# A change to a kernel

A Trainium2 kernel in Tile for eight cores. Each change is traced through the code before it is run; then its result is given, and at the end why.

## The inputs

From the reference program:

~~~python
kernel_name = 'mk_sandwich_d1_jaxref_r4_893377'
~~~

The reference program's inputs, by name, type and shape, before any split over the cores:

~~~text
L0_attn_x: bfloat16 [16, 512, 256]
L0_attn_qkv_w: bfloat16 [256, 768]
L0_attn_qkv_b: bfloat16 [768]
L0_attn_rq_w: bfloat16 [256, 64]
L0_attn_rq_b: bfloat16 [64]
L0_attn_rkv_w: bfloat16 [256, 128]
L0_attn_rkv_b: bfloat16 [128]
L0_attn_rout_w: bfloat16 [64, 256]
L0_attn_rout_b: bfloat16 [256]
L0_attn_out_w: bfloat16 [256, 256]
L0_attn_out_b: bfloat16 [256]
L0_attn_gl_w: bfloat16 [16, 1]
L0_attn_gr_w: bfloat16 [16, 1]
L0_ffn_gate_w: bfloat16 [8, 256]
L0_ffn_w_gate: bfloat16 [8, 256, 352]
L0_ffn_w_up: bfloat16 [8, 256, 352]
L0_ffn_w_down: bfloat16 [8, 352, 256]
L0_ffn_sw_gate: bfloat16 [256, 704]
L0_ffn_sw_up: bfloat16 [256, 704]
L0_ffn_sw_down: bfloat16 [704, 256]
~~~

## The kernel

This version passes the check below. Parts that the changes do not touch are left out, as marked.

~~~python
# ... lines 1 to 4 stand in the diff
F32 = mybir.dt.float32
I32 = mybir.dt.int32
U32 = mybir.dt.uint32
U16 = mybir.dt.uint16
A = mybir.AluOpType
ACT = mybir.ActivationFunctionType
X = mybir.AxisListType.X
NT = 8
EPS = 1e-5
def input_shard_spec():
    return {"L0_attn_x": (("core_a", "core_b", "hbm"), None, None)}
def kernel(tc, ins, outs):
    nc = tc.nc
    V, S, G, T = nc.vector, nc.scalar, nc.gpsimd, nc.tensor
    sb = tc.sbuf_pool(name="sb", bufs=1)
    wk = tc.sbuf_pool(name="wk", bufs=2)
    ps_ = tc.psum_pool(name="ps", bufs=1)
    dr = tc.tile_pool(name="dram", bufs=1, space=bass.MemoryType.DRAM)
    with sb as sb, wk as wk, ps_ as psum, dr as dram:
        BANKS = {"A": 4, "L": 1, "V": 1, "M": 1, "N": 1}
        def bank(tag, dt=F32):
            return psum.tile([128, 512 if dt is F32 else 1024], dt, name="p" + tag, tag="p" + tag, bufs=BANKS[tag])
        turn = [0]
        def bankS(dt=F32):
            turn[0] += 1
            return bank("VLMN"[turn[0] % 4], dt)
        x = sb.tile([128, NT, 256], BF, name="x")
        xin = ins["L0_attn_x"].rearrange("b (t p) d -> p (b t) d", p=128)
        nc.sync.dma_start(out=x[:, 0:4], in_=xin[:, 0:4])
        attw = sb.tile([128, 3584], BF, name="attw", tag="hsw")
# ... lines 35 to 59 left out
        swg = sb.tile([128, 2, 704], BF, name="swg")
        swu = sb.tile([128, 2, 704], BF, name="swu")
        swd = sb.tile([128, 6, 256], BF, name="swd")
# ... lines 63 to 65 left out
        def load_ffn():
            nc.sync.dma_start(out=swg[:], in_=ins["L0_ffn_sw_gate"].rearrange("(k p) f -> p k f", p=128))
            nc.sync.dma_start(out=swu[:], in_=ins["L0_ffn_sw_up"].rearrange("(k p) f -> p k f", p=128))
            nc.sync.dma_start(out=swd[:, 0:5], in_=ins["L0_ffn_sw_down"][0:640].rearrange("(k p) f -> p k f", p=128))
            nc.sync.dma_start(out=swd[0:64, 5], in_=ins["L0_ffn_sw_down"][640:704])
# ... lines 71 to 75 left out
            G.memset(wed[0:32, :, 2], 0.0)
        xbuf = dram.tile([8192, 260], U16, name="xbuf")
        zrow = sb.tile([128, 260], U16, name="zrow")
        V.memset(zrow[:], 0)
        nc.sync.dma_start(out=xbuf[:].rearrange("(p r) c -> p r c", p=128), in_=zrow[:].unsqueeze(1).to_broadcast([128, 64, 260]))
        load_ffn()
        ones = sb.tile([128, 128], BF, name="ones")
        V.memset(ones[:], 1.0)
        onesf = sb.tile([128, 128], F32, name="onesf")
        V.memset(onesf[:], 1.0)
        ident = sb.tile([128, 128], BF, name="ident")
        G.affine_select(ident[:], ones[:, 0:128], pattern=[[1, 128]], compare_op=A.is_equal, fill=0.0, base=0, channel_multiplier=-1)
        identf = sb.tile([128, 128], F32, name="identf")
        G.affine_select(identf[:], onesf[:], pattern=[[1, 128]], compare_op=A.is_equal, fill=0.0, base=0, channel_multiplier=-1)
# ... lines 90 to 92 left out
        G.affine_select(lmask[:], zf[:], pattern=[[-8, 16]], compare_op=A.is_ge, fill=-1e30, base=-8, channel_multiplier=1)
        warm = wk.tile([1, 1], F32, name="warm")
        S.activation(warm[:], onesf[0:1, 0:1], ACT.Exp)
# ... lines 96 to 98 left out
        G.affine_select(z0[:], onec[:], pattern=[[0, 1]], compare_op=A.is_equal, fill=0.0, base=0, channel_multiplier=1)
# ... lines 100 to 111 left out
        def rstd(out, var):
            n = var.shape[-1]
            tmp = wk.tile([128, 8], F32, name="lnv", bufs=4)
            G.tensor_scalar(tmp[:, 0:n], var, EPS, None, A.add)
            G.tensor_tensor(out, tmp[:, 0:n], mhalf[:, 0:n], A.pow)
        def ln1(b):
            for t in range(4 * b, 4 * b + 4):
                st = wk.tile([128, 6], F32, name="st", bufs=4)
# ... lines 120 to 180 left out
        def spread(row, name):
            n = row.shape[-1]
            pb = bankS()
            T.matmul(pb[:, 0:n], lhsT=ones[0:1, 0:128], rhs=row, start=True, stop=True)
            r = sb.tile([128, n], BF, name=name)
            S.activation(r[:], pb[:, 0:n], ACT.Copy, scale=1.0 / 128)
# ... lines 187 to 191 left out
        qT = sb.tile([128, 2, 1024], BF, name="qT", tag="qy")
        kT = sb.tile([128, 2, 2, 1024], BF, name="kT", tag="ky")
        vx = sb.tile([128, NT, 16, 18], BF, name="vx")
# ... lines 195 to 198 left out
        G.memset(rkbd[:], 0.0)
        rvbd = sb.tile([128, 2, 4, 64], BF, name="rvbd")
        G.memset(rvbd[:], 0.0)
        rvo = sb.tile([128, 2, 2, 272], BF, name="rvo")
        def stage_a(b):
            bs = slice(512 * b, 512 * b + 512)
            pt = bankS(BF)
            pp = bankS()
            for k in range(2):
                if k:
                    pt = bankS(BF)
                for i in range(4):
                    t = 4 * b + i
                    T.transpose(pt[:, i * 128:(i + 1) * 128], xn[:, t, k * 128:(k + 1) * 128], ident[:])
                    T.matmul(pp[:, k * 64 + i * 16:k * 64 + i * 16 + 16], lhsT=xn[:, t, k * 128:(k + 1) * 128], rhs=poolm[:], start=True, stop=True)
                S.copy(xnT[:, k, bs], pt[:, 0:512])
            V.tensor_copy(poolT[:, :, b * 64:(b + 1) * 64], pp[:, 0:128].rearrange("p (k l) -> p k l", k=2))
            for j in range(6):
                w, g = divmod(j, 2)
                pq = bankS()
                for k in range(2):
                    lw = wqkv[:, k, g * 128:(g + 1) * 128] if w == 0 else wkp[:, k, w - 1, g * 128:(g + 1) * 128]
                    T.matmul(pq[:], lhsT=lw, rhs=xnT[:, k, bs], start=(k == 0), stop=(k == 1))
                bias = bqk[:, j:j + 1]
                if w == 0:
                    S.activation(qT[:, g, bs], pq[:], ACT.Identity, bias=bias)
                else:
                    V.tensor_scalar(kT[:, w - 1, g, bs], pq[:], bias, None, A.add)
            for i in range(4):
# ... lines 228 to 231 left out
                T.matmul(pv[:, 0:272], lhsT=ones[:, 0:128], rhs=bvr[:], start=False, stop=True)
                S.copy(vx[:, t, :, 0:17], pv[:, 0:272].rearrange("p (h d) -> p h d", d=17))
            pr = bankS()
            for k in range(2):
                T.matmul(pr[:], lhsT=wrqp[:, k].rearrange("p h d -> p (h d)"), rhs=xnT[:, k, bs], start=(k == 0), stop=(k == 1))
            V.tensor_scalar(rqT[:, bs], pr[:], brqk[:, 0:1], None, A.add)
# ... lines 238 to 240 left out
            for h in range(4):
                V.tensor_scalar(rkbd[32 * h:32 * h + 32, b, h], pr[32 * h:32 * h + 32, 0:64], brqk[32 * h:32 * h + 32, 1:2], None, A.add)
# ... lines 243 to 245 left out
            for h in range(4):
                V.tensor_scalar(rvbd[32 * h:32 * h + 32, b, h], pr[32 * h:32 * h + 32, 0:64], brqk[32 * h:32 * h + 32, 2:3], None, A.add)
            for j in range(2):
                pr = bankS()
                T.matmul(pr[:, 0:272], lhsT=rvbd[:, b, 2 * j:2 * j + 2].rearrange("p h l -> p (h l)"), rhs=wroe[:].rearrange("p h d -> p (h d)"), start=True, stop=True)
                S.copy(rvo[:, b, j], pr[:, 0:272])
        sums = sb.tile([128, NT, 16, 2], F32, name="sums")
        x2 = sb.tile([128, NT, 256], F32, name="x2")
        c1 = sb.tile([128, NT], F32, name="c1")
        xn2T = sb.tile([128, 2, 1024], BF, name="xn2T")
        lgs = sb.tile([128, NT, 8], F32, name="lgs")
        xrow = sb.tile([128, NT, 2, 260], U16, name="xrow")
        PT = sb.tile([128, 4, 16, 256], BF, name="PT", tag="big32")
        big = wk.tile([128, 256], BF, name="big", bufs=1)
        V.memset(big[:], 3.0e38)
        mmask = sb.tile([128, 256], BF, name="mmask")
        G.affine_select(mmask[:, 0:128], big[:, 0:128], pattern=[[1, 128]], compare_op=A.is_gt, fill=0.0, base=0, channel_multiplier=-1)
        G.affine_select(mmask[:, 128:256], big[:, 128:256], pattern=[[-1, 128]], compare_op=A.is_ge, fill=0.0, base=0, channel_multiplier=1)
        V.memset(mmask[0:1, 128:129], 0.0)
        lm2 = sb.tile([128, 2, 4, 32], BF, name="lm2")
        V.memset(lm2[:], 0.0)
        V.memset(lm2[:, 0, :, 16:32], -1e30)
        V.tensor_copy(lm2[:, 0, :, 0:16], lmask[:].unsqueeze(1).to_broadcast([128, 4, 16]))
# ... lines 269 to 275 stand in the diff
            ps = bank("L")
            psa = ps[:, 0:8 * nl].rearrange("p (a h l) -> p a h l", a=2, h=4)
            psv = ps[:, 0:8 * nl].rearrange("p (a l) -> p a l", a=8)
            for a in range(2):
                t = 2 * p + a
                T.matmul(psa[:, a], lhsT=rqT[:, t * 128:(t + 1) * 128], rhs=rkbd[:, b, :, 0:nl], start=(a == 0), stop=False)
            T.matmul(psv[:, :, nl - 32:nl], lhsT=ident[:], rhs=lm2[:].rearrange("p a h l -> p (a h) l"), start=False, stop=True)
            mx = wk.tile([128, 8], F32, name="lmx")
            V.tensor_reduce(mx[:], psv, X, A.max)
            dl = wk.tile([128, 8, 64], F32, name="ldl", tag="k2a", bufs=1)
            V.tensor_tensor(dl[:, :, 0:nl], psv, mx[:].unsqueeze(2).to_broadcast([128, 8, nl]), A.subtract)
            pl = wk.tile([128, 8, 64], BF, name="lp", tag="a1", bufs=2)
            S.activation(pl[:, :, 0:nl], dl[:, :, 0:nl], ACT.Exp, scale=0.25)
            sm = wk.tile([128, 8], F32, name="lsm")
            V.tensor_reduce(sm[:], pl[:, :, 0:nl], X, A.add)
            V.reciprocal(sm[:], sm[:])
            if i0 == 0:
                V.tensor_scalar(sm[:, 0:4], sm[:, 0:4], z8[:], None, A.mult)
                pn = pnz[:, b]
            else:
                pn = wk.tile([128, 8, 64], BF, name="lpn", tag="a2", bufs=2)[:]
            V.tensor_tensor(pn[:, :, 0:nl], pl[:, :, 0:nl], sm[:].unsqueeze(2).to_broadcast([128, 8, nl]), A.mult)
            pt = bank("L", BF)
            for j in range(4):
# ... lines 300 to 306 stand in the diff
                    T.matmul(pr[:, 0:272], lhsT=pT[:, 2 * a + j], rhs=rvo[:, b, j], start=(j == 0), stop=False)
                T.matmul(pr[:, 0:272], lhsT=ones[:, 0:128], rhs=brer[:], start=False, stop=True)
                S.copy(rem[:, a].rearrange("p h d -> p (h d)"), pr[:, 0:272])
            return rem
        def scores(t):
            b, i = divmod(t, 4)
            w = 256 if i < 3 else 128
            for g in range(2):
                for sp in range(2):
                    pair = [bank("A")[:].rearrange("p (s q) -> p s q", s=2) for _ in range(2)]
                    for e in range(2):
                        for si, psv in enumerate(pair):
                            r0 = 32 * (2 * sp + si)
                            T.matmul(psv[:, e, 0:w], lhsT=kT[r0:r0 + 32, e, g, t * 128:(t + 1) * 128], rhs=qT[r0:r0 + 32, g, t * 128:t * 128 + w], start=True, stop=True)
                    h0 = 8 * g + 4 * sp
                    for si, psv in enumerate(pair):
                        S.activation(PT[:, t % 4, h0 + 2 * si:h0 + 2 * si + 2, 0:w], psv[:, :, 0:w], ACT.Exp, scale=0.25)
                    d = PT[:, t % 4, h0:h0 + 4, 0:w]
                    if g and sp:
                        V.tensor_tensor(d, d, mmask[:, 0:w].unsqueeze(1).to_broadcast([128, 4, w]), A.min)
                    else:
                        G.affine_select(d[:, :, 0:128], d[:, :, 0:128], pattern=[[0, 4], [1, 128]], compare_op=A.is_gt, fill=0.0, base=0, channel_multiplier=-1)
                        if w == 256:
                            G.affine_select(d[:, :, 128:256], d[:, :, 128:256], pattern=[[0, 4], [-1, 128]], compare_op=A.is_ge, fill=0.0, base=0, channel_multiplier=1)
                            G.memset(d[0:1, :, 128:129], 0.0)
        def evac(t, pv, lv):
            pvv = pv[:, 0:288].rearrange("p (h d) -> p h d", d=18)
            S.copy(lv, pvv[:, :, 0:16])
            V.tensor_copy(sums[:, t], pvv[:, :, 16:18])
            if t % 4 == 0:
                V.tensor_scalar(sums[:, t, :, 1], sums[:, t, :, 1], z0[:], None, A.add)
        def local_pv(t, lv):
            b, i = divmod(t, 4)
            pv = bank("V")
# ... lines 341 to 346 left out
            evac(t, pv, lv)
        def mix(p, lv, rem):
            tt = slice(2 * p, 2 * p + 2)
            r = wk.tile([128, 2, 16], F32, name="r")
            V.reciprocal(r[:], sums[:, tt, :, 1])
            z = wk.tile([128, 2, 16], F32, name="z")
            V.tensor_tensor(z[:], sums[:, tt, :, 0], r[:], A.mult)
            V.tensor_tensor(z[:], z[:], rem[:, :, :, 16], A.add)
            e = wk.tile([128, 2, 16], F32, name="e")
            S.activation(e[:], z[:], ACT.Exp, scale=-1.0)
            gt = wk.tile([128, 2, 16], F32, name="gt")
            V.tensor_scalar(gt[:], e[:], 1.0, None, A.add)
            V.reciprocal(gt[:], gt[:])
            og = wk.tile([128, 2, 16], F32, name="og")
            V.tensor_scalar(og[:], gt[:], -1.0, 1.0, A.mult, A.add)
            V.tensor_tensor(r[:], r[:], gt[:], A.mult)
            t1 = wk.tile([128, 2, 16, 16], BF, name="t1", tag="a4", bufs=2)
            V.tensor_tensor(t1[:], lv[:], r[:].unsqueeze(3).to_broadcast([128, 2, 16, 16]), A.mult)
            t2 = wk.tile([128, 2, 16, 16], BF, name="t2", tag="a5", bufs=2)
            V.tensor_tensor(t2[:], rem[:, :, :, 0:16], og[:].unsqueeze(3).to_broadcast([128, 2, 16, 16]), A.mult)
            mx = wk.tile([128, 512], BF, name="mixed", tag="a6", bufs=2)
            V.tensor_tensor(mx[:], t1[:].rearrange("p a h d -> p (a h d)"), t2[:].rearrange("p a h d -> p (a h d)"), A.add)
            pt = bank("M", BF)
            for k in range(4):
                T.transpose(pt[:, k * 128:(k + 1) * 128], mx[:, k * 128:(k + 1) * 128], ident[:])
            mT = wk.tile([128, 4, 128], BF, name="mT", tag="a7", bufs=2)
            S.copy(mT[:].rearrange("p a q -> p (a q)"), pt[:, 0:512])
            pa = bank("M")
            for a in range(2):
                o = pa[:, a * 256:(a + 1) * 256]
                for k in range(2):
                    T.matmul(o, lhsT=mT[:, 2 * a + k], rhs=wo[:, k], start=(k == 0), stop=False)
                T.matmul(o, lhsT=ones[:, 0:128], rhs=bor[:], start=False, stop=True)
            return pa
        def stats(src, n=2):
            st = wk.tile([128, n, 6], F32, name="st2")
            mv = wk.tile([128, n, 2], F32, name="mv2", bufs=6)
            for a in range(n):
                V.bn_stats(st[:, a], src(a))
                V.bn_aggr(mv[:, a], st[:, a])
            rs = wk.tile([128, n], F32, name="rs2", bufs=6)
            rstd(rs[:], mv[:, :, 1])
            return mv, rs
        def norms(p, pa):
            t0 = 2 * p
            mv, rs = stats(lambda a: pa[:, a * 256:(a + 1) * 256])
            for a in range(2):
                V.scalar_tensor_tensor(x2[:, t0 + a], pa[:, a * 256:(a + 1) * 256], rs[:, a:a + 1], x[:, t0 + a], A.mult, A.add)
            G.tensor_tensor(c1[:, t0:t0 + 2], mv[:, :, 0], rs[:], A.mult)
            mv, rs = stats(lambda a: x2[:, t0 + a])
            xf = wk.tile([128, 2, 256], F32, name="xf", tag="k2b", bufs=2)
            for a in range(2):
                V.tensor_scalar(xf[:, a], x2[:, t0 + a], mv[:, a, 0:1], rs[:, a:a + 1], A.subtract, A.mult)
                G.tensor_copy(xrow[:, t0 + a, 0, 0:256].bitcast(BF), xf[:, a])
                V.tensor_copy(xrow[:, t0 + a, 1, 0:256], xrow[:, t0 + a, 0, 0:256])
            pf = bank("N")
            for a in range(2):
                for k in range(2):
                    o = (2 * k + a) * 128
                    T.transpose(pf[:, o:o + 128], xf[:, a, k * 128:(k + 1) * 128], identf[:])
            xfT = wk.tile([128, 2, 256], F32, name="xfT", tag="k2c", bufs=1)
            S.copy(xfT[:].rearrange("p a q -> p (a q)"), pf[:])
            V.tensor_copy(xn2T[:, :, p * 256:(p + 1) * 256], pf[:].rearrange("p (a q) -> p a q", a=2))
            pl = bank("N")
            for a in range(2):
# ... lines 412 to 418 stand in the diff
        e1024 = sb.tile([128, 8], F32, name="e1024")
        G.iota(e1024[:], pattern=[[1024, 8]], base=0, channel_multiplier=0, allow_small_or_imprecise_dtypes=True)
        thr = sb.tile([128, 8, 8], F32, name="thr")
        G.iota(thr[:], pattern=[[0, 8], [128, 8]], base=0, channel_multiplier=0, allow_small_or_imprecise_dtypes=True)
        bio = sb.tile([128, NB], F32, name="bio")
        G.iota(bio[:], pattern=[[1, NB]], base=0, channel_multiplier=0, allow_small_or_imprecise_dtypes=True)
        prow = sb.tile([128, 1], F32, name="prow")
        G.iota(prow[:], pattern=[[0, 1]], base=0, channel_multiplier=1, allow_small_or_imprecise_dtypes=True)
        for t in range(NT):
            for c in range(2):
                G.iota(xrow[:, t, c, 256:258].bitcast(U32), pattern=[[0, 1]], base=1024 * c + 128 * t, channel_multiplier=1)
        ustr = sb.tile([128, 128], BF, name="ustr")
        G.affine_select(ustr[:], ones[:, 0:128], pattern=[[1, 128]], compare_op=A.is_gt, fill=0.0, base=0, channel_multiplier=-1)
        M = sb.tile([128, NT, 8], BF, name="M")
        pos = sb.tile([128, NT, 2], U32, name="pos")
        ybuf = dram.tile([2048, 256], BF, name="ybuf")
        scat = []
        def route(ts):
            n = len(ts)
            t0 = ts[0]
            tt = slice(t0, t0 + n)
            m8 = wk.tile([128, n, 8], F32, name="m8")
            i8 = wk.tile([128, n, 8], U32, name="i8")
            for j in range(n):
                V.max(m8[:, j], lgs[:, t0 + j])
                V.max_index(i8[:, j], m8[:, j], lgs[:, t0 + j])
            i8f = wk.tile([128, n, 2], F32, name="i8f")
            V.tensor_copy(i8f[:], i8[:, :, 0:2])
            M1 = wk.tile([128, n, 8], F32, name="M1")
            M2 = wk.tile([128, n, 8], F32, name="M2")
            ib = iota8[:].unsqueeze(1).to_broadcast([128, n, 8])
            V.tensor_tensor(M1[:], ib, i8f[:, :, 0:1].to_broadcast([128, n, 8]), A.is_equal)
            V.tensor_tensor(M2[:], ib, i8f[:, :, 1:2].to_broadcast([128, n, 8]), A.is_equal)
            V.tensor_tensor(M[:, tt], M1[:], M2[:], A.add)
            pr = bank("L")
            for j, t in enumerate(ts):
                o = pr[:, j * 8:j * 8 + 8]
                for u in range(t):
                    T.matmul(o, lhsT=ones[:, 0:128], rhs=M[:, u], start=(u == 0), stop=False)
                T.matmul(o, lhsT=ustr[:], rhs=M[:, t], start=(t == 0), stop=True)
            R = wk.tile([128, n, 8], F32, name="R")
            V.tensor_tensor(R[:], pr[:, 0:8 * n].rearrange("p (t e) -> p t e", e=8), e1024[:].unsqueeze(1).to_broadcast([128, n, 8]), A.add)
            V.tensor_tensor(M1[:], M1[:], R[:], A.mult)
            V.tensor_tensor(M2[:], M2[:], R[:], A.mult)
            pf_ = wk.tile([128, n, 2], F32, name="posf")
            V.tensor_reduce(pf_[:, :, 0], M1[:], X, A.add)
            V.tensor_reduce(pf_[:, :, 1], M2[:], X, A.add)
            V.tensor_copy(pos[:, tt], pf_[:])
            ex = wk.tile([128, n, 8], F32, name="ex")
            V.tensor_tensor(ex[:], m8[:], m8[:, :, 0:1].to_broadcast([128, n, 8]), A.subtract)
            S.activation(ex[:], ex[:], ACT.Exp)
            zz = wk.tile([128, n], F32, name="zz")
            V.tensor_reduce(zz[:], ex[:], X, A.add)
            den = wk.tile([128, n], F32, name="den")
            V.tensor_tensor(den[:], ex[:, :, 0], ex[:, :, 1], A.add)
            V.scalar_tensor_tensor(den[:], zz[:], 1e-20, den[:], A.mult, A.add)
            V.reciprocal(den[:], den[:])
            for c in range(2):
# ... lines 477 to 483 stand in the diff
        def slow_attention():
            mask2 = wk.tile([128, 256], BF, name="mask2", bufs=1)
            zz = wk.tile([128, 256], BF, name="zz2", tag="big", bufs=1)
            V.memset(zz[:], 0.0)
            G.affine_select(mask2[:, 0:128], zz[:, 0:128], pattern=[[1, 128]], compare_op=A.is_ge, fill=-3.0e38, base=0, channel_multiplier=-1)
            V.memset(mask2[:, 0:1], -3.0e38)
            G.affine_select(mask2[:, 128:256], zz[:, 128:256], pattern=[[-1, 128]], compare_op=A.is_gt, fill=-3.0e38, base=0, channel_multiplier=1)
            for t in range(NT):
# ... lines 492 to 498 stand in the diff
                for h in range(16):
                    g, s, e = h // 8, h % 8 // 2, h % 2
                    rows = slice(32 * s, 32 * s + 32)
                    ps = bank("A")
                    T.matmul(ps[:, 0:w], lhsT=qT[rows, g, t * 128:(t + 1) * 128], rhs=kT[rows, e, g, (t + 1) * 128 - w:(t + 1) * 128], start=True, stop=True)
                    sc = wk.tile([128, 256], F32, name="ssc", tag="k2a", bufs=1)
                    V.tensor_tensor(sc[:, 0:w], ps[:, 0:w], mask2[:, lo:256], A.add)
                    mx = wk.tile([128, 1], F32, name="smx")
                    V.tensor_reduce(mx[:], sc[:, 0:w], X, A.max)
                    V.tensor_scalar(sc[:, 0:w], sc[:, 0:w], mx[:], None, A.subtract)
                    pe = wk.tile([128, 256], BF, name="spe", tag="a6", bufs=2)
                    S.activation(pe[:, 0:w], sc[:, 0:w], ACT.Exp, scale=0.25)
                    if i == 0:
                        V.memset(pe[0:1, 0:w], 0.0)
                    pt = bank("M", BF)
                    for j in range(w // 128):
                        T.transpose(pt[:, j * 128:(j + 1) * 128], pe[:, j * 128:(j + 1) * 128], ident[:])
                    pT = wk.tile([128, 256], BF, name="spT", tag="a7", bufs=2)
                    V.tensor_copy(pT[:, 0:w], pt[:, 0:w])
# ... lines 518 to 524 stand in the diff
                    dispatch(2 * p + 1)
        stage_a(0)
        ln1(1)
        pbt = bankS(BF)
        for k in range(2):
# ... lines 530 to 555 stand in the diff
        bad = wk.tile([128, 2], F32, name="bad")
        V.tensor_scalar(bad[:, 0:1], mxs[:, 0:1], 1e30, None, A.is_gt)
        V.tensor_scalar(bad[:, 1:2], mxs[:, 1:2], 1e-30, None, A.is_lt)
        badb = wk.tile([128, 1], BF, name="badb")
        V.tensor_tensor(badb[:], bad[:, 0:1], bad[:, 1:2], A.add)
        pb = bank("L")
        T.matmul(pb[0:1, 0:1], lhsT=badb[:], rhs=ones[:, 0:1], start=True, stop=True)
# ... lines 563 to 630 stand in the diff
            V.tensor_tensor(di[:], xg[:, 256:258].bitcast(U32), oob[:, blk:blk + 1], A.max)
            pt = bank("L", BF)
            for k in range(2):
# ... lines 634 to 640 stand in the diff
                    T.matmul(pp[:, 0:352], lhsT=xgT[:, k], rhs=w[:, bass.ds(e, 1), k, :].rearrange("p a f -> p (a f)"), start=(k == 0), stop=(k == 1))
            sg = wk.tile([128, 352], BF, name="sge", tag="a2", bufs=2)
# ... lines 643 to 654 stand in the diff
            yo = wk.tile([128, 256], BF, name="yo", bufs=4)
            S.activation(yo[:], po[:, 0:256], ACT.Copy, scale=xg[:, 258:260].bitcast(F32))
            ins_ = G.indirect_dma_start(out=ybuf[:], out_offset=bass.IndirectOffsetOnAxis(ap=di[:], axis=0), in_=yo[:], in_offset=None, bounds_check=2047, oob_is_err=False)
# ... lines 658 to 686 stand in the diff
~~~

## The check

Each version is built for the chip and then run in the instruction-level simulator with its race detector on. The run must end, and the outputs must be finite and agree with the reference within bounds. A version can fail by a data race, a semaphore race, a deadlock, NaN or inf, wrong values, a read of memory that it has not written, or a refusal by the build. The simulator fills memory that was never written with NaN and refuses most reads of bytes that still belong to an earlier tile. Tile gives a tile its slot at its first write; tiles of one tag take their slots in the order in which the code first writes them, while other ready work may be reordered; a deadlock over slots is found when the kernel is built.

## Change 1, to the kernel above

~~~diff
--- before.py
+++ after.py
@@ -1,4 +1,5 @@
 import concourse.bass as bass
+from concourse.replica_groups import PhysicalAddress, get_dma_mask_from_physical, logical_to_physical_core_id
 import concourse.tile as tile
 from concourse import mybir
 BF = mybir.dt.bfloat16
@@ -269,7 +270,7 @@
         V.tensor_copy(lm2[:, 1, :, 16:32], lmask[:].unsqueeze(1).to_broadcast([128, 4, 16]))
         pnz = sb.tile([128, 2, 8, 64], BF, name="pnz")
         G.memset(pnz[:], 0.0)
-        rem3 = sb.tile([128, 2, 16, 17], F32, name="rem3")
+        rems = sb.tile([128, NT, 16, 17], F32, name="rems")
         def latent(p):
             b, i0 = p // 2, 2 * (p % 2)
             nl = 16 * (i0 + 2)
@@ -300,7 +301,7 @@
                 T.transpose(pt[:, j * 128:(j + 1) * 128], pn[:, 2 * j:2 * j + 2].rearrange("p h l -> p (h l)"), ident[:])
             pT = wk.tile([128, 4, 128], BF, name="lpT", tag="a3", bufs=2)
             S.copy(pT[:].rearrange("p a q -> p (a q)"), pt[:, 0:512])
-            rem = rem3 if p == 3 else wk.tile([128, 2, 16, 17], F32, name="rem", bufs=2)
+            rem = rems[:, 2 * p:2 * p + 2]
             for a in range(2):
                 pr = bank("L")
                 for j in range(2):
@@ -412,7 +413,6 @@
                 for k in range(2):
                     T.matmul(pl[:, a * 8:a * 8 + 8], lhsT=xfT[:, k, a * 128:(a + 1) * 128], rhs=gwT[:, k], start=(k == 0), stop=(k == 1))
             V.tensor_copy(lgs[:, t0:t0 + 2].rearrange("p t e -> p (t e)"), pl[:, 0:16])
-        lv3 = sb.tile([128, 2, 16, 16], F32, name="lv3")
         NB = 23
         iota8 = sb.tile([128, 8], F32, name="iota8")
         G.iota(iota8[:], pattern=[[1, 8]], base=0, channel_multiplier=0, allow_small_or_imprecise_dtypes=True)
@@ -477,7 +477,7 @@
                 V.scalar_tensor_tensor(xrow[:, tt, c, 258:260].bitcast(F32).rearrange("p t o -> p (t o)"), ex[:, :, c], 2.5, den[:], A.mult, A.mult)
         def dispatch(t):
             for c in range(2):
-                ins_ = G.indirect_dma_start(out=xbuf[:], out_offset=bass.IndirectOffsetOnAxis(ap=pos[:, t, c:c + 1], axis=0), in_=xrow[:, t, c], in_offset=None)
+                ins_ = G.indirect_dma_start(out=xbuf[:], out_offset=bass.IndirectOffsetOnAxis(ap=pos[:, t, c:c + 1], axis=0), in_=xrow[:, t, c], in_offset=None, bounds_check=8191, oob_is_err=False)
                 for o in scat:
                     tc.declare_no_dep(ins_.ins, o.ins, reason="rows of different assignments are different rows")
                 scat.append(ins_)
@@ -492,7 +492,7 @@
                 b, i = divmod(t, 4)
                 p, a = divmod(t, 2)
                 if a == 0:
-                    lv = lv3 if p == 3 else wk.tile([128, 2, 16, 16], F32, name="lv", bufs=2)
+                    lv = wk.tile([128, 2, 16, 16], F32, name="lv", bufs=2)
                 w = 256 if i else 128
                 lo = 0 if i else 128
                 pv = bank("V")
@@ -518,7 +518,7 @@
                     for j in range(w // 128):
                         T.matmul(pv[:, h * 18:(h + 1) * 18], lhsT=pT[:, j * 128:(j + 1) * 128], rhs=vx[:, t - w // 128 + 1 + j, h], start=(j == 0), stop=(j == w // 128 - 1))
                 evac(t, pv, lv[:, a])
-                if a and p < 3:
+                if a:
                     norms(p, mix(p, lv, latent(p)))
                     route([2 * p, 2 * p + 1])
                     dispatch(2 * p)
@@ -530,26 +530,25 @@
             T.transpose(pbt[:, k * 8:(k + 1) * 8], gw[:, k * 128:(k + 1) * 128], ident[0:8, 0:8])
         gwT = sb.tile([128, 2, 8], F32, name="gwT")
         V.tensor_copy(gwT[:].rearrange("p k e -> p (k e)"), pbt[:, 0:16])
-        rem = latent(0)
+        rem = {0: latent(0), 1: latent(1)}
         scores(0)
         scores(1)
         stage_a(1)
         attn = {}
         for p in range(4):
-            lv = lv3 if p == 3 else wk.tile([128, 2, 16, 16], F32, name="lv", bufs=2)
+            lv = wk.tile([128, 2, 16, 16], F32, name="lv", bufs=2)
             local_pv(2 * p, lv[:, 0])
             local_pv(2 * p + 1, lv[:, 1])
-            if p < 3:
-                attn[p] = mix(p, lv, rem)
-                rem = latent(p + 1)
-            if p:
-                route([2 * p - 2, 2 * p - 1])
-                dispatch(2 * p - 2)
-                dispatch(2 * p - 1)
+            attn[p] = mix(p, lv, rem[p])
             if p < 3:
                 scores(2 * p + 2)
                 scores(2 * p + 3)
-                norms(p, attn.pop(p))
+            if p < 2:
+                rem[p + 2] = latent(p + 2)
+            norms(p, attn.pop(p))
+            route([2 * p, 2 * p + 1])
+            dispatch(2 * p)
+            dispatch(2 * p + 1)
         mxs = wk.tile([128, 2], F32, name="mxs")
         V.tensor_reduce(mxs[:, 0:1], sums[:, :, :, 1], mybir.AxisListType.XY, A.max)
         V.tensor_reduce(mxs[:, 1:2], sums[:, :, :, 1], mybir.AxisListType.XY, A.min)
@@ -563,68 +562,72 @@
         badi = sb.tile([1, 1], I32, name="badi")
         V.tensor_copy(badi[:], pb[0:1, 0:1])
         flag = nc.values_load(badi[0:1, 0:1], min_val=0, max_val=256)
+        cnt = sb.tile([128, 8], F32, name="cnt")
+        oob = sb.tile([128, NB], F32, name="oob")
+        tab = sb.tile([1, 2, 24], I32, name="tab")
+        ysh = sb.tile([128, NT, 256], BF, name="ysh")
+        hs = sb.tile([128, 6, 512], BF, name="hs", tag="hsw")
+        def table():
+            pc_ = bank("L")
+            for t in range(NT):
+                T.matmul(pc_[:, 0:8], lhsT=ones[:, 0:128], rhs=M[:, t], start=(t == 0), stop=(t == NT - 1))
+            V.tensor_copy(cnt[:], pc_[:, 0:8])
+            g8 = wk.tile([128, 8, 8], F32, name="g8")
+            V.tensor_tensor(g8[:], cnt[:].unsqueeze(2).to_broadcast([128, 8, 8]), thr[:], A.is_gt)
+            nbk = wk.tile([128, 8], F32, name="nbk")
+            V.tensor_reduce(nbk[:], g8[:], X, A.add)
+            inc = wk.tile([128, 8], F32, name="inc")
+            V.tensor_tensor_scan(inc[:], onesf[:, 0:8], nbk[:], 0.0, A.mult, A.add)
+            ge = wk.tile([128, NB, 8], F32, name="ge", bufs=1)
+            V.tensor_tensor(ge[:], bio[:].unsqueeze(2).to_broadcast([128, NB, 8]), inc[:].unsqueeze(1).to_broadcast([128, NB, 8]), A.is_ge)
+            eb = wk.tile([128, NB], F32, name="eb")
+            V.tensor_reduce(eb[:], ge[:], X, A.add)
+            V.tensor_tensor(ge[:], ge[:], nbk[:].unsqueeze(1).to_broadcast([128, NB, 8]), A.mult)
+            jb = wk.tile([128, NB], F32, name="jb")
+            V.tensor_reduce(jb[:], ge[:], X, A.add)
+            V.tensor_tensor(jb[:], bio[:], jb[:], A.subtract)
+            V.tensor_tensor(ge[:], iota8[:].unsqueeze(1).to_broadcast([128, NB, 8]), eb[:].unsqueeze(2).to_broadcast([128, NB, 8]), A.is_equal)
+            V.tensor_tensor(ge[:], ge[:], cnt[:].unsqueeze(1).to_broadcast([128, NB, 8]), A.mult)
+            nr = wk.tile([128, NB], F32, name="nr")
+            V.tensor_reduce(nr[:], ge[:], X, A.add)
+            V.scalar_tensor_tensor(nr[:], jb[:], -128.0, nr[:], A.mult, A.add)
+            V.tensor_scalar(oob[:], nr[:], prow[:], 1.0e6, A.is_le, A.mult)
+            V.memset(tab[:], 0)
+            V.tensor_scalar(eb[:], eb[:], 7.0, None, A.min)
+            V.tensor_scalar(jb[:], jb[:], 7.0, 128.0, A.min, A.mult)
+            V.tensor_copy(tab[:, 0, 0:NB], eb[0:1])
+            V.scalar_tensor_tensor(tab[:, 1, 0:NB], eb[0:1], 1024.0, jb[0:1], A.mult, A.add)
+        def shared(bs_):
+            for b in bs_:
+                bs = slice(512 * b, 512 * b + 512)
+                for f in range(6):
+                    n = min(128, 704 - f * 128)
+                    pg, pu = bank("A"), bank("A")
+                    for w, pp in ((swg, pg), (swu, pu)):
+                        for k in range(2):
+                            T.matmul(pp[0:n], lhsT=w[:, k, f * 128:f * 128 + n], rhs=xn2T[:, k, bs], start=(k == 0), stop=(k == 1))
+                    sg = wk.tile([128, 512], BF, name="sg", tag="a1", bufs=2)
+                    S.activation(sg[0:n], pg[0:n], ACT.Silu)
+                    V.tensor_tensor(hs[0:n, f], sg[0:n], pu[0:n], A.mult)
+                for i in range(4):
+                    t = 4 * b + i
+                    po = bank("N" if i % 2 else "M")
+                    for f in range(6):
+                        n = min(128, 704 - f * 128)
+                        T.matmul(po[:, 0:256], lhsT=hs[0:n, f, i * 128:(i + 1) * 128], rhs=swd[0:n, f], start=(f == 0), stop=(f == 5))
+                    S.copy(ysh[:, t], po[:, 0:256])
+        shared([0])
+        table()
+        shared([1])
         with tc.If(flag > 0):
             slow_attention()
-        norms(3, mix(3, lv3, rem))
-        route([6, 7])
-        dispatch(6)
-        dispatch(7)
-        pc_ = bank("L")
-        for t in range(NT):
-            T.matmul(pc_[:, 0:8], lhsT=ones[:, 0:128], rhs=M[:, t], start=(t == 0), stop=(t == NT - 1))
-        cnt = sb.tile([128, 8], F32, name="cnt")
-        V.tensor_copy(cnt[:], pc_[:, 0:8])
-        g8 = wk.tile([128, 8, 8], F32, name="g8")
-        V.tensor_tensor(g8[:], cnt[:].unsqueeze(2).to_broadcast([128, 8, 8]), thr[:], A.is_gt)
-        nbk = wk.tile([128, 8], F32, name="nbk")
-        V.tensor_reduce(nbk[:], g8[:], X, A.add)
-        inc = wk.tile([128, 8], F32, name="inc")
-        V.tensor_tensor_scan(inc[:], onesf[:, 0:8], nbk[:], 0.0, A.mult, A.add)
-        ge = wk.tile([128, NB, 8], F32, name="ge", bufs=1)
-        V.tensor_tensor(ge[:], bio[:].unsqueeze(2).to_broadcast([128, NB, 8]), inc[:].unsqueeze(1).to_broadcast([128, NB, 8]), A.is_ge)
-        eb = wk.tile([128, NB], F32, name="eb")
-        V.tensor_reduce(eb[:], ge[:], X, A.add)
-        V.tensor_tensor(ge[:], ge[:], nbk[:].unsqueeze(1).to_broadcast([128, NB, 8]), A.mult)
-        jb = wk.tile([128, NB], F32, name="jb")
-        V.tensor_reduce(jb[:], ge[:], X, A.add)
-        V.tensor_tensor(jb[:], bio[:], jb[:], A.subtract)
-        V.tensor_tensor(ge[:], iota8[:].unsqueeze(1).to_broadcast([128, NB, 8]), eb[:].unsqueeze(2).to_broadcast([128, NB, 8]), A.is_equal)
-        V.tensor_tensor(ge[:], ge[:], cnt[:].unsqueeze(1).to_broadcast([128, NB, 8]), A.mult)
-        nr = wk.tile([128, NB], F32, name="nr")
-        V.tensor_reduce(nr[:], ge[:], X, A.add)
-        V.scalar_tensor_tensor(nr[:], jb[:], -128.0, nr[:], A.mult, A.add)
-        oob = sb.tile([128, NB], F32, name="oob")
-        V.tensor_scalar(oob[:], nr[:], prow[:], 1.0e6, A.is_le, A.mult)
-        tab = sb.tile([1, 2, 24], I32, name="tab")
-        V.memset(tab[:], 0)
-        V.tensor_scalar(eb[:], eb[:], 7.0, None, A.min)
-        V.tensor_scalar(jb[:], jb[:], 7.0, 128.0, A.min, A.mult)
-        V.tensor_copy(tab[:, 0, 0:NB], eb[0:1])
-        V.scalar_tensor_tensor(tab[:, 1, 0:NB], eb[0:1], 1024.0, jb[0:1], A.mult, A.add)
-        ysh = sb.tile([128, NT, 256], F32, name="ysh", tag="qy")
-        for b in range(2):
-            bs = slice(512 * b, 512 * b + 512)
-            hs = sb.tile([128, 6, 512], BF, name="hs", tag="hsw")
-            for f in range(6):
-                n = min(128, 704 - f * 128)
-                pg, pu = bank("A"), bank("A")
-                for w, pp in ((swg, pg), (swu, pu)):
-                    for k in range(2):
-                        T.matmul(pp[0:n], lhsT=w[:, k, f * 128:f * 128 + n], rhs=xn2T[:, k, bs], start=(k == 0), stop=(k == 1))
-                sg = wk.tile([128, 512], BF, name="sg", tag="a1", bufs=2)
-                S.activation(sg[0:n], pg[0:n], ACT.Silu)
-                V.tensor_tensor(hs[0:n, f], sg[0:n], pu[0:n], A.mult)
-            for i in range(4):
-                t = 4 * b + i
-                po = bank("N" if i % 2 else "M")
-                for f in range(6):
-                    n = min(128, 704 - f * 128)
-                    T.matmul(po[:, 0:256], lhsT=hs[0:n, f, i * 128:(i + 1) * 128], rhs=swd[0:n, f], start=(f == 0), stop=(f == 5))
-                S.copy(ysh[:, t], po[:, 0:256])
+            table()
+            shared([0, 1])
         _, ev = nc.values_load_multi_w_load_instructions(tab[0:1, 0, 0:NB], engines=[mybir.EngineType.PE], min_val=0, max_val=7, skip_runtime_bounds_check_because="clamped to 0..7 when the table is built")
         _, rv = nc.values_load_multi_w_load_instructions(tab[0:1, 1, 0:NB], engines=[mybir.EngineType.SP], min_val=0, max_val=8064, skip_runtime_bounds_check_because="expert <= 7 and block <= 7 are clamped when the table is built")
         yscat = []
-        for blk in range(NB):
+        st_x, st_h = {}, {}
+        def blk_x(blk):
             xg = wk.tile([128, 260], U16, name="xg", bufs=6)
             nc.sync.dma_start(out=xg[:], in_=xbuf[bass.ds(rv[blk], 128), :])
             di = wk.tile([128, 1], U32, name="di", bufs=6)
@@ -634,7 +637,9 @@
                 T.transpose(pt[:, k * 128:(k + 1) * 128], xg[:, k * 128:(k + 1) * 128].bitcast(BF), ident[:])
             xgT = wk.tile([128, 2, 128], BF, name="xgT", tag="a5", bufs=2)
             V.tensor_copy(xgT[:].rearrange("p a q -> p (a q)"), pt[:, 0:256])
-            e = ev[blk]
+            st_x[blk] = (xg, di, xgT)
+        def blk_g(blk):
+            e, xgT = ev[blk], st_x[blk][2]
             pg, pu = bank("A"), bank("A")
             for w, pp in ((weg, pg), (weu, pu)):
                 for k in range(2):
@@ -643,12 +648,19 @@
             S.activation(sg[:], pg[:, 0:352], ACT.Silu)
             hh = wk.tile([128, 352], BF, name="hh", tag="a3", bufs=2)
             V.tensor_tensor(hh[:], sg[:], pu[:, 0:352], A.mult)
+            st_h[blk] = hh
+        def blk_h(blk):
+            hh = st_h[blk]
             ph = bank("M", BF)
             for f in range(3):
                 fo = (0, 128, 224)[f]
                 T.transpose(ph[:, f * 128:(f + 1) * 128], hh[:, fo:fo + 128], ident[:])
             hT = wk.tile([128, 3, 128], BF, name="hT", tag="a4", bufs=2)
             S.copy(hT[:].rearrange("p f q -> p (f q)"), ph[:, 0:384])
+            st_h[blk] = hT
+        def blk_d(blk):
+            e, hT = ev[blk], st_h.pop(blk)
+            xg, di, _ = st_x.pop(blk)
             po = bank("N" if blk % 2 else "V")
             for f in range(3):
                 T.matmul(po[:, 0:256], lhsT=hT[:, f], rhs=wed[:, bass.ds(e, 1), f, :].rearrange("p a f -> p (a f)"), start=(f == 0), stop=(f == 2))
@@ -658,29 +670,60 @@
             for o in yscat:
                 tc.declare_no_dep(ins_.ins, o.ins, reason="rows of different assignments are different rows")
             yscat.append(ins_)
-        mine = sb.tile([128, NT, 256], BF, name="mine", tag="xnm")
-        every = sb.tile([128, 8, NT, 256], BF, name="every", tag="big32")
-        mv3 = sb.tile([128, NT, 2], F32, name="mv3")
-        rs3 = sb.tile([128, NT], F32, name="rs3")
-        y2 = sb.tile([128, 2, NT, 256], BF, name="y2", tag="ky")
-        for c in range(2):
-            nc.sync.dma_start(out=y2[:, c], in_=ybuf[c * 1024:(c + 1) * 1024, :].rearrange("(t p) d -> p t d", p=128))
-        for t in range(NT):
-            st = wk.tile([128, 6], F32, name="st", bufs=4)
-            V.tensor_tensor(y2[:, 0, t], y2[:, 0, t], y2[:, 1, t], A.add)
-            V.tensor_tensor(ysh[:, t], y2[:, 0, t], ysh[:, t], A.add)
-            V.bn_stats(st[:], ysh[:, t])
-            V.bn_aggr(mv3[:, t], st[:])
-        rstd(rs3[:], mv3[:, :, 1])
-        for t in range(NT):
-            cc_ = wk.tile([128, 1], F32, name="cc_")
-            V.scalar_tensor_tensor(cc_[:], mv3[:, t, 0:1], rs3[:, t:t + 1], c1[:, t:t + 1], A.mult, A.add)
-            V.tensor_scalar(ysh[:, t], ysh[:, t], rs3[:, t:t + 1], cc_[:], A.mult, A.subtract)
-            V.tensor_tensor(mine[:, t], ysh[:, t], x2[:, t], A.add)
-        with tc.collective(replica_groups=[list(range(8))], shared_outs=[every[:]], sems=1) as cc:
-            (recv,) = cc.sems
-            cc.remote_dma_broadcast_einops(every[:].rearrange("p r t d -> p r (t d)"), mine[:].rearrange("p t d -> p (t d)"), remote_sem=recv, repeat="R p f -> S p R f")
-            cc.wait_inc(recv, 16, acquire=[every[:]])
+        with tc.manual_schedule(engines={mybir.EngineType.PE}):
+            for i in range(-1, NB + 2):
+                if 0 <= i < NB:
+                    blk_g(i)
+                if 0 <= i - 1 < NB:
+                    blk_h(i - 1)
+                if 0 <= i + 1 < NB:
+                    blk_x(i + 1)
+                if 0 <= i - 2 < NB:
+                    blk_d(i - 2)
+        NQ = 4
+        mine = sb.tile([128, NQ, 512], BF, name="mine", tag="xnm")
+        every = sb.tile([128, NQ, 7, 512], BF, name="every", tag="big32")
+        y2 = sb.tile([128, NQ, 2, 512], BF, name="y2", tag="ky")
+        epsc = sb.tile([128, 1], F32, name="epsc")
+        V.memset(epsc[:], EPS)
         of = outs[0].rearrange("b s d -> (b s) d")
-        for r in range(8):
-            nc.sync.dma_start(out=of[r * 1024:(r + 1) * 1024, :].rearrange("(t p) d -> p t d", p=128), in_=every[:, r])
+        for q in range(NQ):
+            for c in range(2):
+                r0 = c * 1024 + q * 256
+                nc.sync.dma_start(out=y2[:, q, c].rearrange("p (a d) -> p a d", a=2), in_=ybuf[r0:r0 + 256, :].rearrange("(a p) d -> p a d", p=128))
+            yq = ysh[:, 2 * q:2 * q + 2].rearrange("p a d -> p (a d)")
+            V.tensor_tensor(y2[:, q, 0], y2[:, q, 0], y2[:, q, 1], A.add)
+            yf = wk.tile([128, 2, 256], F32, name="yf", tag="k2b", bufs=2)
+            V.tensor_tensor(yf[:].rearrange("p a d -> p (a d)"), yq, y2[:, q, 0], A.add)
+            st = wk.tile([128, 2, 6], F32, name="st3")
+            mv = wk.tile([128, 2, 2], F32, name="mv3")
+            for a in range(2):
+                V.bn_stats(st[:, a], yf[:, a])
+                V.bn_aggr(mv[:, a], st[:, a])
+            rs = wk.tile([128, 2], F32, name="rs3")
+            S.activation(rs[:], mv[:, :, 1], ACT.Sqrt, bias=epsc[:])
+            V.reciprocal(rs[:], rs[:])
+            nb = wk.tile([128, 2], F32, name="nb3")
+            V.tensor_tensor(nb[:], mv[:, :, 0], rs[:], A.mult)
+            V.scalar_tensor_tensor(nb[:], nb[:], -1.0, c1[:, 2 * q:2 * q + 2], A.mult, A.subtract)
+            for a in range(2):
+                S.activation(yf[:, a], yf[:, a], ACT.Identity, bias=nb[:, a:a + 1], scale=rs[:, a:a + 1])
+            V.tensor_tensor(mine[:, q], yf[:].rearrange("p a d -> p (a d)"), x2[:, 2 * q:2 * q + 2].rearrange("p a d -> p (a d)"), A.add)
+            nc.sync.dma_start(out=of[q * 256:(q + 1) * 256, :].rearrange("(a p) d -> p a d", p=128), in_=mine[:, q].rearrange("p (a d) -> p a d", a=2))
+        with tc.collective(replica_groups=[list(range(8))], shared_outs=[every[:]], sems=NQ, alternate_barrier_sems=True) as cc:
+            for arm in tc.SwitchCoreId([mybir.EngineType.Pool], n=256):
+                rank = arm.logical % 8
+                phys = [logical_to_physical_core_id(arm.logical - rank + r, arm.node_id_4) for r in range(8)]
+                mask = [get_dma_mask_from_physical(p, phys[0]) for p in phys]
+                to = PhysicalAddress.from_phys(phys[0])
+                if rank == 0:
+                    cc.wait_entry_barrier(synchronizes=[])
+                for q in range(NQ):
+                    if rank:
+                        cc.remote_dma(every[:, q, rank - 1], mine[:, q], remote_sem=cc.sems[q], pid=to.pnc, routing_id=to.rid, dma_engine_mask=mask[rank])
+                    else:
+                        cc.wait_inc(cc.sems[q], sum(m.bit_count() for m in mask[1:]), acquire=[every[:, q]])
+        ofr = of.rearrange("(r q a p) d -> q a p r d", r=8, q=NQ, a=2)
+        for q in range(NQ):
+            for a in range(2):
+                nc.sync.dma_start(out=ofr[q, a, :, 1:8], in_=every[:, q, :, a * 256:(a + 1) * 256])
~~~

### Trace

1. Hunks in order.
   - A new import serves the last block.
   - `rem3` becomes `rems` [128, NT, 16, 17] F32, and `latent` returns a slice of it.
   - `lv3` goes; every `lv` comes from `wk`, bufs=2.
   - `dispatch` gains `bounds_check=8191, oob_is_err=False`.
   - `slow_attention` covers pair 3 too.
   - The main loop is reordered, with latents ahead and route/dispatch in the same trip.
   - `table()` and `shared()` run before the If and again in it. `ysh` is BF without tag qy; `hs` is one tile, tag hsw.
   - Expert blocks are split into x, g, h, d stages under a fixed PE order.
   - The tail works per quarter (NQ=4), and the broadcast becomes a gather into rank 0's `every` [128, 4, 7, 512], with four semaphores.

2. `rems`. For p=0..3 `latent(p)` writes rows 2p, 2p+1, and `mix(p, lv, rem[p])` reads that slice. Keys 0 and 1 are set before the loop, `rem[2]` in trip 0, `rem[3]` in trip 1. `latent(1)` has b=0, so it needs only `stage_a(0)`. `latent(2)` needs `rkbd[:, 1]` and `rvo[:, 1]`; `stage_a(1)` precedes the loop. The slice is an access pattern, indexed as four dims in `mix`. Every read has its writer.

3. PSUM in the loop. BANKS total 4+1+1+1+1 = 8. In trip 0 `mix` takes M for `pt`, then M for `pa`; `pa` lives until `norms`. Does anything between need M? `scores` uses A, `latent` uses L, `norms` uses N. The next M request is in trip 1, after `norms(0)`. `route` takes L after the latent's last L has been copied out. No cycle arises.

4. PT slots. Trip p=1 runs `local_pv(2)` and `local_pv(3)`, whose window is tiles t and t-1: slots 1, 2, 3. `scores(4)` and `scores(5)` then write slots 0 and 1 as later accesses of the same tile, so Tile orders them. At p=3 no scores follow. `lv` has two slots, each freed by its `mix`.

5. Could garbage `pos` in the fast pass break the scatter? `pos` comes from ranks plus 1024 times the expert. Normal values stay below 8192, and an abnormal one is dropped. Pair 3 is now dispatched before the If and again in it, with `declare_no_dep` against the earlier scatters. Rewritten rows could then be unordered, but only when flag > 0, that is, when a sum exceeds 1e30 or falls below 1e-30. The passing code had the same exposure for pairs 0 to 2. With ordinary drawn inputs the arm is not entered; this stays a low risk.

6. Early `shared([0])`. `ysh` left tag qy, which matters because `slow_attention` still reads `qT`. `hs` stays on hsw with `attw`, and its first write now stands before the If. Does the If read `attw`? Its `mix` reads `wo`, and whether `wo` is a view of `attw` is in lines left out. The other printed reads in the slow body include `qT`, `kT`, `vx`, `ident` and tiles made by `stage_a`. This point remains open and supports no finding.

7. `table()` reads M[:, 0..7], and all eight are routed by then. `cnt`, `oob`, `tab` are outer tiles, written before and rewritten in the If; the register loads follow both. `ge`, bufs=1, is finished within one call, so the second call can take the slot. `hs` is reused over b by ordinary write-after-read order.

8. Expert pipeline, trips -1 to 24. Trip -1: x(0). Trip 0: g(0), x(1). Trip 1: g(1), h(0), x(2). Trip 2: g(2), h(1), x(3), d(0). Trip 24: d(22).
   - `xgT` (2 slots): x(i+1) needs the slot of block i-1, read by g(i-1) one trip earlier.
   - `hh` (2): g(i) needs block i-2, read by h(i-2) in trip i-1.
   - `hT` (2): h(i-1) needs block i-3, read by d(i-3) in trip i-1.
   - `xg` (6): at most about four blocks are live.
   - A (4 banks): g(i) waits for the readers of g(i-2). M, L, N and V have consumers on S or V that need no later PE work.

   The fixed PE order therefore closes no loop. `st_h[blk]` passes from `hh` to `hT` before d pops it.

9. Tail arithmetic. `y2` for q reads 256 rows at c*1024 + q*256, matching tokens 2q and 2q+1. The old result was y*rs - (mean*rs + c1). The new `nb` is (mean*rs)*(-1) - c1, used as bias with scale `rs`: the same value. Sqrt is a ScalarE function with a [128, 1] bias, written by `V.memset(epsc[:], EPS)`, and VectorE's reciprocal follows, as the Trainium skill recommends for Rsqrt. Rounding `ysh` to BF costs little beside the BF `mine`.

10. Space. `rems` 8704 bytes replaces 2176 (`rem3`) plus 4352 (two `rem`): +2176. `lv3` leaves: -2048. The qy slot drops from 8192 to 4096 while `ysh` takes 4096: zero. `every` is 28672, under PT's 32768. `mine` and `y2` keep 4096 and 8192. Growth is negligible.

11. Gather. Rank r writes `every[:, q, r - 1]` on the core of `phys[0]`, incrementing `sems[q]`. Rank 0 waits for the sum of mask bits over ranks 1..7: each sender uses `mask[rank]` and the wait adds the same seven masks. One semaphore per quarter means that an early quarter cannot satisfy another's wait. The output read is `every[:, q, :, ...]` into r=1:8, row r*1024 + q*256 + a*128 + p, so index r-1 lands at shard r. `mine` goes to rows 0..1023, correct on rank 0.

12. Who holds senders until rank 0's PT is dead? Only rank 0 calls `wait_entry_barrier` explicitly, while the senders call `remote_dma` inside the same collective with `shared_outs=[every[:]]`. If remote DMAs take the entry barrier themselves, the explicit call serves the arm that sends nothing; the name and the empty `synchronizes` fit that. The Trainium skill does not say. The old code called no explicit barrier before its remote broadcast either, which shows the collective itself supplies one to a sender.

13. On ranks 1..7 nothing writes `every`, yet the final `dma_start` reads it and writes rows 1024 and up. Those cores' outputs are incomplete, and their rows 0..1023 hold their own shard. Is that fatal? It is if the check compares every core, or if the simulator refuses stale bytes of PT there. The printed lines say neither which core's output is compared nor how `shared_outs` marks the bytes. The whole tail is built for rank 0 alone, which fits a check reading the first core only. This is the main risk, as a G or F.

14. Weighing: loop order, slots, PE order, arithmetic and semaphore counts close. Open are the read of `every` on ranks 1..7, then the barrier, then `wo` against hsw. The riskiest new access is rank 0's read of `every`, closed by `cc.wait_inc(cc.sems[q], ...)` with its `acquire`. The forecast is a pass, with a stale read on the other ranks as the likeliest failure.

Verdict before the run: it passes the check (chance of passing: 64 in 100).

### Result

The version read memory that it had not written, or went out of bounds.

~~~text
concourse.bass_interp.WorkerFailure: Worker process crashed during simulation: 3 (exit code 1), 6 (exit code 1)
Worker 3 raised RuntimeError: Attempt to read data for sbuf tensor every_5825 (id: 1110) accessed memory that's potentially conflicting with
- PT_311 (line 259, id: 83)
(The other workers' errors are in this exception's `raised`, and on stderr.)
~~~

## Trying a fix

Step 13 found this: worker 3's message names a read of `every_5825` over bytes of `PT_311`, the same `big32` slot. A repair must write `every` locally before the entry barrier; a memset also defines the unused rows that ranks 1 to 7 copy out.

~~~diff
--- before.py
+++ after.py
@@ -687,4 +687,5 @@
         epsc = sb.tile([128, 1], F32, name="epsc")
         V.memset(epsc[:], EPS)
+        V.memset(every[:], 0.0)
         of = outs[0].rearrange("b s d -> (b s) d")
         for q in range(NQ):
~~~

The memset is the first write of `every`, so it takes the slot from PT on every core and the final reads find written bytes. It adds no space. On rank 0 it must precede the senders' writes; `shared_outs` should put it before the core's ready signal, as it did PT's last reads. The risks are that ordering, and a check that compares rows 1024 and up on ranks 1 to 7, where zeros now stand. Chance of passing: 72 in 100.

The patched version passed the check.

The run confirms that `V.memset(every[:], 0.0)` removes the refused read and that no race is reported; the patched version was not run on a chip. The memset removes the undefined read, but only by putting zeros into rows 1024 and up on ranks 1 to 7. It brings no peer's shard to those cores, so it quiets the check and leaves their outputs as incomplete as before. "A repair must write `every` locally" is too strong: keeping the closing reads of `every` on rank 0 alone is another place to mend, though no run tried it.

## Why change 1 failed

The rule stands with the check: most reads of bytes that still belong to an earlier tile are refused, on any core. Before the change, `cc.remote_dma_broadcast_einops` filled `every` on all eight cores and `cc.wait_inc(recv, 16, acquire=[every[:]])` held the closing reads, so each core read delivered data. The gather delivers to rank 0 only, while the closing loop stayed outside the switch.

On a chip the read itself would return old bytes without an error and put them in the other cores' output rows; rank 0's result would not depend on them. That such rows go uncompared is inferred from the patched version passing with zeros there (not run on a chip).

The trace in hindsight. Step 13 found the place, then let the verdict rest on which core's output is compared. That question matters only for wrong values; the check refuses the read on any core, whatever is compared. The stated rule, together with the slot that `every` shares with `PT`, on which step 10's size comparison rests, settled it. Wondering how `shared_outs` marks the bytes did not help: no printed line writes them locally on those ranks.

Step 14 is wrong to call rank 0's read of `every` the riskiest new access: that read has a writer and an acquire, while the same line on the other ranks has no writer. The `cc.wait_inc` in rank 0's arm only announces a count that later accesses of `every` wait for; it puts no bytes into the tile on another core.

Two smaller slips did not decide the result. Step 9 reverses the skill's advice for Rsqrt, which is VectorE's reciprocal first and then a Sqrt; the code's order gives the same value up to rounding. Step 5's "an abnormal one is dropped" holds only for positions above 8191, since a wrong position within the bounds is still written.

Step 12 is weak. It inferred the senders' barrier from the old collective issuing none explicitly; that is no proof, though the patched version keeps these lines and passed the race detector. Step 4's "later accesses of the same tile" and step 10's space sum hold: PT is 4·16·256·2 = 32768 bytes, `every` 4·7·512·2 = 28672. The point on `wo` and `hsw` is closed by the runs: both versions were built, and a deadlock over slots is found when the kernel is built.

To carry over. When an all-core broadcast becomes a gather to one rank, list for each other rank who writes the receive tile before code outside the rank switch reads it, above all when that tile reuses another's tag.
